# A change to a kernel

A Trainium2 kernel in raw Bass. Each change is traced through the code before it is run; then its result is given, and at the end why.

## The inputs

From the reference program:

~~~python
kernel_name = 'mk_conv_preact_d2_conv_nchw1024_r2_dc38d5'
_drawn_inputs = setup_inputs
def setup_inputs(seed: int=0):
    np.random.seed(seed)
    _w = jnp.asarray
    def _rec_inputs():
        import jax
        import jax.numpy as jnp
        _gk = jax.random.key(seed)
        x = -0.000125 + 0.9999 * jax.random.normal(jax.random.fold_in(_gk, 1), (8, 512, 32, 32), jnp.float32)
        return x
    x = _rec_inputs()
    def _L0_conv_setup():
        import jax, jax.numpy as jnp
        import numpy as np
        CS = 5
        PAD = CS // 2
        EPS = 1e-12
        key = jax.random.key(seed)
        k1, k2, k3 = jax.random.split(key, 3)
        B, C, H, W = (8, 512, 32, 32)
        OC, INC = (512, C + CS * CS)
        feature = jax.random.normal(k1, (B, C, H, W), dtype=jnp.float32)
        conv_w = jax.random.normal(k2, (OC, INC), dtype=jnp.float32) * 0.02
        conv_b = jax.random.normal(k3, (OC,), dtype=jnp.float32) * 0.02
        return {'feature': feature, 'conv_w': conv_w, 'conv_b': conv_b}
    _L0_conv_all = _L0_conv_setup()
    _L0_conv_in = {k: v for k, v in _L0_conv_all.items() if k in ('conv_w', 'conv_b')}
    del _L0_conv_all
    def _L1_conv_setup():
        import jax, jax.numpy as jnp
        import numpy as np
        K = 5
        PAD = K // 2
        EPS = 1e-12
        key = jax.random.key(seed)
        k1, k2, k3 = jax.random.split(key, 3)
        b, c, h, w = (8, 512, 32, 32)
        out_ch = 512
        feature = jax.random.normal(k1, (b, c, h, w), dtype=jnp.float32)
        conv_w = jax.random.normal(k2, (out_ch, c + K * K), dtype=jnp.float32) * 0.02
        conv_b = jax.random.normal(k3, (out_ch,), dtype=jnp.float32) * 0.02
        return {'feature': feature, 'conv_w': conv_w, 'conv_b': conv_b}
    _L1_conv_all = _L1_conv_setup()
    _L1_conv_in = {k: v for k, v in _L1_conv_all.items() if k in ('conv_w', 'conv_b')}
    del _L1_conv_all
    return {'x': x, 'L0_conv_conv_w': _L0_conv_in['conv_w'], 'L0_conv_conv_b': _L0_conv_in['conv_b'], 'L1_conv_conv_w': _L1_conv_in['conv_w'], 'L1_conv_conv_b': _L1_conv_in['conv_b']}
def setup_inputs(seed=0):
    import zlib
    import numpy as np
    out = dict(_drawn_inputs(seed))
    spreads = {}
    factors = {'L0_conv_conv_b': 4.569, 'L1_conv_conv_b': 4.788}
    for name, (base, spread) in spreads.items():
        noise = np.random.default_rng([zlib.crc32(name.encode()), seed]).standard_normal(out[name].shape)
        drawn = base * np.exp(spread * noise) if base else spread * noise
        out[name] = jnp.asarray(drawn.astype(out[name].dtype))
    for name, factor in factors.items():
        out[name] = (out[name] * factor).astype(out[name].dtype)
    return out
~~~

## The kernel

This version passes the check below. Parts that the changes do not touch are left out, as marked.

~~~python
from contextlib import ExitStack
import concourse.bass as bass
from concourse import mybir
ALU = mybir.AluOpType
ACT = mybir.ActivationFunctionType
AX = mybir.AxisListType
F32 = mybir.dt.float32
F16 = mybir.dt.float16
I32 = mybir.dt.int32
P = 128
HALF = 512
BATCHES, LAYERS = 8, 2
UNITS = BATCHES * LAYERS
TEAM = 4
RING = 4
XRING = 5
V_SCALE = 256.0
W_SCALE = 1024.0
def unit_layer(u):
    return u // TEAM % LAYERS
def unit_batch(u):
    return u // (LAYERS * TEAM) * TEAM + u % TEAM
ORDER = [(unit_layer(u), unit_batch(u)) for u in range(UNITS)]
assert sorted(ORDER) == [(l, b) for l in range(LAYERS) for b in range(BATCHES)]
def build(nc, x, w0, b0, w1, b1, out):
    B, C, HI, WI = x.shape
    PIX = HI * WI
    KT = C // P
    CI = w0.shape[1]
    S = 5
    R = S // 2
    NS = S * S
    GROUP = C // 32
    TR, TC = 8, 16
    DOWN, ACROSS = HI // TR, WI // TC
    BLOCKS = DOWN * ACROSS
    BR, BC = TR + 2 * R, TC + 2 * R
    BAND = BR * BC
    PAIRS = DOWN
    REACH = 2 * R * BC + S
    CENTRE = R * BC + R
    SPAN = HALF // WI
    PW = WI + 2 * R
    PSZ = PW * (HI + 2 * R)
    RN_ROW = NS
    BACK = NS + 1
    NROWS = BACK + NS
    HALVES = 2
    FOLD = BLOCKS // HALVES
    H_PART = 64
    FRAME = (HI // HALVES + 2 * R) * PW
    HALF_PSZ = PSZ // HALVES
    QUARTERS = 4
    QROWS = HI // QUARTERS
    QPIX = QROWS * WI
    QRUN = QROWS * PW
    QPARTS = NS * QUARTERS
    B_PITCH = PSZ
    A_PITCH = S * (B_PITCH + PW) - 1
    ROWS_SZ = (NS + 1) * PSZ + S * A_PITCH
    WL_PITCH = BLOCKS * BAND + 4
    HL_PITCH = TC * (WL_PITCH + 1) - BC
    GSZ = TR * HL_PITCH + TC
    HELD = TC + R
    GROUPS = 2 * KT
    BANKS = 5
    BN = 6
# ... lines 68 to 73 left out
    with ctx:
        def sb(name, shape, dt):
            return ctx.enter_context(nc.sbuf_tensor(name, shape, dt))
        def ps(name, shape, dt):
            return ctx.enter_context(nc.psum_tensor(name, shape, dt))
        def sem(name):
            return ctx.enter_context(nc.semaphore(name))
        band_dram = nc.dram_tensor("band_dram", (2, GSZ), F32)
        rows_dram = nc.dram_tensor("rows_dram", (2, ROWS_SZ), F32)
# ... lines 83 to 102 left out
        ident = sb("ident", [P, P], F32)
# ... lines 104 to 119 left out
        wup = sb("wup", [P, LAYERS, KT], F32)
# ... lines 121 to 123 left out
        w_raw = [a[:, 0:KT * CI].rearrange("p (t n) -> p t n", t=KT) for a in (
            w_raw0,
            xs[:, XRING - 1, :, :].rearrange("p t n -> p (t n)"))]
        conv_ps = ps("conv_ps", [P, BANKS, HALF], F32)
        gram_ps = ps("gram_ps", [P, 2, HALF], F32)
        turn_ps = ps("turn_ps", [P, HALF], F32)
        const_step = sem("const_step")
        w_in = [[sem(f"w_in{l}_{m}") for m in range(KT)] for l in range(LAYERS)]
        bias_in = [sem(f"bias_in{l}") for l in range(LAYERS)]
        x_in = [[sem(f"x_in{q}_{t}") for t in range(KT)] for q in range(XRING)]
        x_out = [sem(f"x_out{t}") for t in range(KT)]
        w_step = sem("w_step")
        w_scaled = sem("w_scaled")
        w_scaled_act = sem("w_scaled_act")
        w_turned = sem("w_turned")
        w_high = sem("w_high")
# ... lines 140 to 165 left out
        CONSTS = 10
        BN_STEPS = KT + KT + 2
        GN_STEPS = 11
        RN_STEPS = 8
        CORR_STEPS = 5
        VOL_PARTS = 3
        W_STEPS = KT + 5
        W_HIGHS = KT + 2
        W_LOWS = KT + 1
        def wait(eng, s, value):
            if value > 0:
                eng.wait_ge(s, value)
        def ring_slot(b):
            return b % XRING
        def valid(u):
            return 0 <= u < UNITS
        def image(a):
            return a.rearrange("p (h w) -> p h w", w=WI)
        def framed(a):
            return a.rearrange("p (h w) -> p h w", w=PW)
        def held_rows(p):
            return max(p * TR - R, 0), min((p + 1) * TR + R, HI)
        def gram_at(u, p):
            return conv_ps[:, p, :] if u == 0 else gram_ps[:, p % 2, :]
        def w_turned_at(l, n):
            if l == 0:
                return gram_ps[:, n % KT, :] if n % KT < 2 else conv_ps[:, 6 - n, :]
            return gram_ps[:, n % 2, :]
        def conv_turn(u, g):
            return (GROUPS - 2) * u + min(g, BANKS)
        def conv_at(u, g):
            if g in IN_GRAM:
                return gram_ps[:, g - BANKS, :]
            return conv_ps[:, (conv_turn(u, g) + PAIRS) % BANKS, :]
        def bank_user(u, g):
            u, g = divmod(conv_turn(u, g) - BANKS, GROUPS - 2)
            return GROUPS * u + (g if g < BANKS else GROUPS - 1)
        def turn_at(k):
            return 3 if k < 7 else 4
        def held(u):
            return 6 if u < 6 else 4
        def v2_at(u, t):
            return w_raw0[:, (t - 2) * PIX:(t - 1) * PIX] if u < 2 and t >= 2 else v2[:, t % 2, :]
        def v2_free(u, t):
            if u < 2:
                return KT * (u - 1) + t + 1
            return KT + t + 1 if u == 2 and t < 2 else KT * u + t - 1
        STEADY = 3
        SLOTS = UNITS + 1
        NORM_AT = 2
        W1_MAX_SLOT, W1_SLOT = 2, 3
        W1_AT = {4: (0, 1), 5: (2, 3), 6: (4,)}
        V2_ON_POOL = (0, 1, 2)
        EARLY = 2
        WARM = 22
        IN_GRAM = (BANKS, BANKS + 1)
        def first_group(k):
            return min(max(7 * k - 1, GROUPS * (k - 1)), GROUPS * UNITS)
        def group_of(k, j):
            i = first_group(k) + j
            return divmod(i, GROUPS) if i < first_group(k + 1) else None
        def views_of_rows(eng, k):
            eng.wait_ge(rows_out, 64 * (k + 1))
            wait(eng, corr_step, CORR_STEPS * k)
            arrived = mirror_in if k >= EARLY else first_mirror_in
            base = k % 2 * ROWS_SZ
            run = QRUN - 2 * R
            quarters = [QRUN, QUARTERS]
            eng.dma_start(mirror[:, 0:run],
                           bass.AP(rows_dram, base + (NS + 1) * PSZ, [[B_PITCH + PW, NS], quarters, [1, run]])
                           ).then_inc(arrived, 16)
            eng.dma_start(rn_own[:, 0:run],
                           bass.AP(rows_dram, base + RN_ROW * PSZ + R * PW + R, [[0, NS], quarters, [1, run]])
                           ).then_inc(arrived, 16)
            eng.dma_start(own[:, 0:run],
                           bass.AP(rows_dram, base + R * PW + R, [[PSZ, NS], quarters, [1, run]])
                           ).then_inc(arrived, 16)
        def views_of_lengths(eng, k):
            eng.wait_ge(rows_out, 64 * (k + 1))
            wait(eng, corr_step, CORR_STEPS * k)
            run = QRUN - 2 * R
            for c in range(QUARTERS):
                eng.dma_start(rn_far[c:QPARTS:QUARTERS, 0:run],
                               bass.AP(rows_dram, k % 2 * ROWS_SZ + RN_ROW * PSZ + c * QRUN, [[1, S], [PW, S], [1, run]])
                               ).then_inc(mirror_in, 16)
        def volume_in(eng, k):
            eng.wait_ge(corr_step, CORR_STEPS * (k + 1))
            wait(eng, conv, GROUPS * (k - 1))
            for at, part in ((0, 0), (32, 1), (64, 0)):
                eng.dma_start(vol[at:at + NS, k % 2, :].rearrange("s (q n) -> s q n", q=QUARTERS),
                               corr_h[:, part, :]).then_inc(vol_in, 16)
        def wait_views(eng, k):
            if k < EARLY:
                eng.wait_ge(first_mirror_in, 16 * 3 * (k + 1))
            eng.wait_ge(mirror_in, 16 * (QUARTERS * (k + 1) + 3 * max(k + 1 - EARLY, 0)))
        block = ctx.enter_context(nc.Block())
        @block.sync
        def _(sp):
            def load(b):
                for t in range(KT):
                    sp.dma_start(xs[:, ring_slot(b), t, :], x_v[b, :, t, :]).then_inc(x_in[ring_slot(b)][t], 16)
            def load_weights(l):
                for m in range(KT):
                    sp.dma_start(w_raw[l][:, m, :], weights[l][m * P:(m + 1) * P, :]).then_inc(w_in[l][m], 16)
            def load_bias(l):
                with nc.allow_non_contiguous_dma(reason="512 bias values, once"):
                    sp.dma_start(bias[:, l, :], biases[l].rearrange("(t p) -> p t", p=P)).then_inc(bias_in[l], 16)
            def tiles_out(u, tiles):
                if valid(u) and unit_layer(u) == 1:
                    b = unit_batch(u)
                    for t in tiles:
                        sp.wait_ge(x_sum, GROUPS * u + 2 * t + 2)
                        sp.dma_start(out_v[b, :, t, :], xs[:, ring_slot(b), t, :]).then_inc(x_out[t], 16)
            def tiles_in(u):
                b = unit_batch(u) + XRING if valid(u) and unit_layer(u) == 1 else BATCHES
                if b < BATCHES:
                    for t in range(KT):
                        sp.wait_ge(x_out[t], 16 * (b - XRING + 1))
                        sp.dma_start(xs[:, ring_slot(b), t, :], x_v[b, :, t, :]).then_inc(x_in[ring_slot(b)][t], 16)
# ... lines 285 to 297 left out
            def rows_to_dram(k):
                sp.wait_ge(rows_a, k + 1)
                wait(sp, corr_step, CORR_STEPS * (k - 1))
                base = k % 2 * ROWS_SZ
                for h in range(HALVES):
                    top = base + h * HALF_PSZ
                    at, n = h * H_PART, slice(h * (FRAME - HALF_PSZ), h * (FRAME - HALF_PSZ) + HALF_PSZ)
                    sp.dma_start(bass.AP(rows_dram, top, [[PSZ, NS + 1], [1, HALF_PSZ]]),
                                 rows[at:at + NS + 1, n]).then_inc(rows_out, 16)
                    sp.dma_start(bass.AP(rows_dram, top + (NS + 1) * PSZ, [[A_PITCH, S], [B_PITCH, S], [1, HALF_PSZ]]),
                                 rows[at + BACK:at + NROWS, n]).then_inc(rows_out, 16)
# ... lines 309 to 326 left out
            for k in range(STEADY, SLOTS):
# ... lines 328 to 333 left out
                tiles_out(k - 1, (0,))
                if k == W1_SLOT:
                    sp.wait_ge(w_turned, LAYERS * (KT + 1))
                    load(TEAM)
# ... lines 338 to 341 left out
        def _(pool):
            pool.memset(avg[:, :], 1.0 / GROUP).then_inc(const_step, 1)
            pool.memset(ident[:, :], 0.0).then_inc(const_step, 1)
            pool.wait_ge(const_step, 2)
            avg_v = avg[:, :].rearrange("p (g c) -> p g c", c=GROUP)
            pool.affine_select(out=avg_v, in_=avg_v, compare_op=ALU.is_ge, fill=0.0, base=0,
                               pattern=[[-GROUP, P // GROUP], [0, GROUP]], channel_multiplier=1
                               ).then_inc(const_step, 1)
            pool.affine_select(out=ident[:, :], in_=ident[:, :], compare_op=ALU.not_equal, fill=1.0, base=0,
                               pattern=[[-1, P]], channel_multiplier=1).then_inc(const_step, 1)
            pool.wait_ge(const_step, 4)
            pool.affine_select(out=avg_v, in_=avg_v, compare_op=ALU.is_ge, fill=0.0, base=GROUP - 1,
                               pattern=[[GROUP, P // GROUP], [0, GROUP]], channel_multiplier=-1
                               ).then_inc(const_step, 1)
            pool.memset(rows[:, :], 0.0).then_inc(const_step, 1)
            pool.memset(band[:, :, :], 0.0).then_inc(const_step, 1)
            pool.memset(vol[:, :, :], 0.0).then_inc(const_step, 1)
            pool.memset(wvol[:, :, :], 0.0).then_inc(const_step, 1)
            pool.memset(nbr[:, :, NROWS:H_PART], 0.0).then_inc(const_step, 1)
            def scaled_weights(l):
                pool.wait_ge(w_step, W_STEPS * (l + 1))
                for m in range(KT if l else 2):
                    pool.tensor_scalar(w_raw[l][:, m, :], w_raw[l][:, m, :], wup[:, l, m:m + 1], 1.0,
                                       ALU.mult, ALU.mult).then_inc(w_scaled, 1)
            def half_weights(l):
                for t in range(KT):
                    pool.wait_ge(w_high, W_HIGHS * l + t + 1)
                    pool.tensor_scalar(whh[:, l, t, :], wh[:, l, t, :], 0.5, 1.0, ALU.mult, ALU.mult
                                       ).then_inc(w_half, 1)
            def double_tiles(u, tiles):
                pool.wait_ge(gn_step, GN_STEPS * (u + 1))
                for t in tiles:
                    wait(pool, low, v2_free(u, t))
                    pool.tensor_scalar(v2_at(u, t), xs[:, ring_slot(unit_batch(u)), t, :],
                                       affine[:, 1, 0, t:t + 1], affine[:, 1, 1, t:t + 1], ALU.mult, ALU.add
                                       ).then_inc(twice, 1)
            scaled_weights(0)
            double_tiles(0, range(KT))
            double_tiles(1, range(KT))
            views_of_lengths(pool, 0)
            volume_in(pool, 0)
            double_tiles(2, range(KT))
            views_of_lengths(pool, 1)
            volume_in(pool, 1)
            for k in range(EARLY, UNITS):
                if k == W1_MAX_SLOT:
                    scaled_weights(1)
                if k == W1_SLOT:
                    half_weights(1)
                views_of_rows(pool, k)
                views_of_lengths(pool, k)
                volume_in(pool, k)
        @block.tensor
        def _(pe):
            pe.wait_ge(const_step, CONSTS)
            def average(u):
                pe.wait_ge(bn_step, BN_STEPS * (u + 1))
                if u > 1:
                    pe.wait_ge(rows_a, u - 1)
                pe.matmul(turn_ps[:, 0:2 * KT], avg[:, :], mv[:, :, :].rearrange("p t s -> p (t s)"),
                          start=True, stop=True).then_inc(group_avg, 1)
            def product(u, p, c, t, part):
                r0, r1 = held_rows(p)
                c0 = 0 if c == 0 else WI - HELD
                at = c * HALF // 2
                return pe.matmul(gram_at(u, p)[:, at:at + HELD * (r1 - r0)],
                                 strips[:, t, c, p * P:(p + 1) * P],
                                 image(opnd[:, u % RING, part, t, :])[:, r0:r1, c0:c0 + HELD],
                                 start=(t == 0 and part == 0 and (u > 0 or c == 0)),
                                 stop=(t == KT - 1 and part == 1 and (u > 0 or c == 1)))
            def first_products():
                for t in range(KT):
                    pe.wait_ge(high, t + 1)
                    pe.wait_ge(stripped, t + 1)
                    pe.wait_ge(low, t + 1)
                    for p in range(PAIRS):
                        for c in range(ACROSS):
                            for part in range(2):
                                last = product(0, p, c, t, part)
                        if t == KT - 1:
                            last.then_inc(gram, 1)
            def products(u, p):
                if p == 0:
                    pe.wait_ge(high, KT * (u + 1))
                    pe.wait_ge(low, KT * (u + 1))
                    pe.wait_ge(stripped, KT * (u + 1))
                pe.wait_ge(band_sb, PAIRS * u + p - 1)
                if u > 1 and p < 2:
                    pe.wait_ge(relu, GROUPS * (u - 2) + BANKS + p + 1)
                if u == W1_SLOT + 1:
                    pe.wait_ge(w_low, W_LOWS * LAYERS)
                for c in range(ACROSS):
                    for t in range(KT):
                        for part in range(2):
                            last = product(u, p, c, t, part)
                last.then_inc(gram, 1)
            def turn_weights(l, n):
                pe.wait_ge(w_scaled_act, 2)
                pe.wait_ge(w_scaled, KT * l + 2)
                bank = w_turned_at(l, n)
                if l == 0 and n == KT:
                    pe.wait_ge(w_low, 1)
                if l == 1:
                    pe.wait_ge(relu, GROUPS * (W1_SLOT - 1) + BANKS + 2)
                if l == 1:
                    pe.wait_ge(band_sb, PAIRS * (W1_SLOT + 1))
                    pe.wait_ge(w_low, W_LOWS + max(n - 1, 0))
                for m in range(KT):
                    cols = slice(n * P, (n + 1) * P) if n < KT else slice(C, CI)
                    last = pe.transpose(bank[0:cols.stop - cols.start, m * P:(m + 1) * P],
                                        w_raw[l][:, m, cols], ident[:, :])
                last.then_inc(w_turned, 1)
            def turn(u):
                pe.wait_ge(rn_step, RN_STEPS * (u + 1))
                pe.wait_ge(gn_step, GN_STEPS * min(u + 1, UNITS - 1) + 1)
                both = nbr[:, :, :].rearrange("p (i h) n -> p i (h n)", h=HALVES)
                for i in range(FOLD):
                    at = i % ACROSS * TC
                    last = pe.transpose(image(turn_ps[0:H_PART + NROWS, :])[:, i // ACROSS * TR:(i // ACROSS + 1) * TR,
                                                                              at:at + TC],
                                        both[:, i, 0:H_PART + NROWS], ident[:, :])
                last.then_inc(turned, 1)
            def channels(u, g):
                l, m, n = unit_layer(u), g // 2, g % 2
                if g in IN_GRAM:
                    wait(pe, band_sb, PAIRS * min(u + 2, UNITS) - 2 + g - BANKS + 1)
                    wait(pe, relu, GROUPS * (u - 1) + g + 1)
                else:
                    wait(pe, relu, bank_user(u, g) + 1)
                if u == 0 and g < BANKS:
                    wait(pe, band_sb, g)
                for t in range(KT):
                    for w, part in ((wh, 0), (wl, 0), (whh, 1)):
                        pe.matmul(conv_at(u, g), w[:, l, t, m * P:(m + 1) * P],
                                  opnd[:, u % RING, part, t, n * HALF:(n + 1) * HALF],
                                  start=(t == 0 and w is wh), stop=False)
            def volume(u, g):
                l, m, n = unit_layer(u), g // 2, g % 2
                if g == 0:
                    pe.wait_ge(vol_in, 16 * VOL_PARTS * (u + 1))
                    if u == 0:
                        pe.wait_ge(w_low, W_LOWS)
                        pe.wait_ge(w_high, W_HIGHS)
                pe.matmul(conv_at(u, g), wvol[0:96, l, m * P:(m + 1) * P],
                          vol[0:96, u % 2, n * HALF:(n + 1) * HALF], start=False, stop=True).then_inc(conv, 1)
            def volumes(u, g):
                if g == held(u):
                    for h in range(g):
                        volume(u, h)
                if g >= held(u):
                    volume(u, g)
            def whole_group(u, g):
                channels(u, g)
                volumes(u, g)
            for n in range(KT + 1):
                turn_weights(0, n)
            average(0)
            pe.wait_ge(gn_step, 1)
            for i in range(WARM):
                pe.matmul(turn_ps[:, :], vol[:, 0, 0:P], vol[:, 1, 0:HALF], start=True, stop=True)
            pe.wait_ge(w_low, KT)
            pe.wait_ge(w_half, KT)
            first_products()
            for g in range(2):
                channels(0, g)
            average(1)
            for g in range(2, 4):
                channels(0, g)
            turn(0)
            channels(0, 4)
            for p in range(PAIRS):
                products(1, p)
            whole_group(0, 5)
            whole_group(0, 6)
            average(2)
            whole_group(0, 7)
            for g in range(2):
                channels(1, g)
            turn(1)
            for g in range(2, 4):
                channels(1, g)
            for p in range(PAIRS):
                products(2, p)
                if p == 1:
                    average(3)
            whole_group(1, 4)
            whole_group(1, 5)
            whole_group(1, 6)
            whole_group(1, 7)
            whole_group(2, 0)
            turn(2)
            for g in range(1, 4):
                whole_group(2, g)
            for k in range(STEADY, SLOTS):
                if valid(k):
                    for p in range(PAIRS):
                        products(k, p)
                        if p == 1 and valid(k + 1):
                            average(k + 1)
                for j in range(GROUPS):
                    for n in W1_AT.get(j, ()) if k == W1_SLOT else ():
                        turn_weights(1, n)
                    job = group_of(k, j)
# ... lines 545 to 547 left out
                    if u == TEAM and g == 0:
                        pe.wait_ge(w_low, W_LOWS * LAYERS)
                        pe.wait_ge(w_half, KT * LAYERS)
                    channels(u, g)
                    if j == turn_at(k) and valid(k):
                        turn(k)
                    volumes(u, g)
        @block.scalar
        def _(act):
            act.wait_ge(const_step, CONSTS)
            act.activation(carrier[:, 0:1], ident[:, 0:1], ACT.Sqrt)
            def high_weights(l, n):
                act.wait_ge(w_turned, (KT + 1) * l + n + 1)
                if n < KT:
                    act.activation(wh[:, l, n, :], w_turned_at(l, n), ACT.Copy).then_inc(w_high, 1)
                    if l == 0:
                        act.wait_ge(w_high, n + 1)
                        act.activation(whh[:, l, n, :], wh[:, l, n, :], ACT.Copy, scale=0.5).then_inc(w_half, 1)
                    return
                for at in (0, 32):
                    act.activation(wvol[at:at + NS, l, :], w_turned_at(l, n)[0:NS, :], ACT.Copy
                                   ).then_inc(w_high, 1)
            def deviations(u):
                act.wait_ge(gn_step, GN_STEPS * u + 4)
                act.activation(gstd[:, :], gvar[:, :], ACT.Sqrt).then_inc(gn_root, 1)
            def norm_tile(u, t):
                if t == 0:
                    act.wait_ge(gn_step, GN_STEPS * (u + 1))
                act.activation(opnd[:, u % RING, 0, t, :], xs[:, ring_slot(unit_batch(u)), t, :], ACT.Identity,
                               bias=affine[:, 0, 1, t:t + 1], scale=affine[:, 0, 0, t:t + 1]).then_inc(high, 1)
            def double_tile(u, t):
                wait(act, low, v2_free(u, t))
                act.activation(v2_at(u, t), xs[:, ring_slot(unit_batch(u)), t, :], ACT.Identity,
                               bias=affine[:, 1, 1, t:t + 1], scale=affine[:, 1, 0, t:t + 1]).then_inc(twice, 1)
            def band_out_of_psum(u, p):
                act.wait_ge(gram, PAIRS * u + p + 1)
                if p == 0:
                    wait(act, band_out, 16 * PAIRS * u)
                r0, r1 = held_rows(p)
                bp, gp = band[:, p, :], gram_at(u, p)
                dst = bass.AP(bp.tensor, bp.offset + (r0 - (p * TR - R)) * BC + R,
                              [list(bp.ap[0]), [BAND - R, ACROSS], [BC, r1 - r0], [1, HELD]])
                src = bass.AP(gp.tensor, gp.offset,
                              [list(gp.ap[0]), [HALF // 2, ACROSS], [HELD, r1 - r0], [1, HELD]])
                act.activation(dst, src, ACT.Copy).then_inc(band_sb, 1)
            def lengths(u):
                act.wait_ge(rn_step, RN_STEPS * u + 1)
                act.activation(nrm[:, :], nsq[:, :], ACT.Sqrt).then_inc(rn_root, 1)
            def rows_out_of_psum(u):
                act.wait_ge(turned, u + 1)
                wait(act, rows_out, 64 * u)
                act.activation(framed(rows[:, :])[:, R:R + HI // HALVES, R:R + WI],
                               image(turn_ps[0:H_PART + NROWS, :]), ACT.Copy).then_inc(rows_a, 1)
            def rectified(u, g):
                l, m = unit_layer(u), g // 2
                if g == 0:
                    act.wait_ge(bias_in[l], 16)
                act.wait_ge(conv, GROUPS * u + g + 1)
                wait(act, x_sum, GROUPS * u + g - 1)
                act.activation(act_out[:, g % 2, :], conv_at(u, g), ACT.Relu,
                               bias=bias[:, l, m:m + 1], scale=wdown[:, l, m:m + 1]).then_inc(relu, 1)
            act.wait_ge(w_step, W_STEPS)
            for m in range(2, KT):
                act.activation(w_raw[0][:, m, :], w_raw[0][:, m, :], ACT.Copy, scale=wup[:, 0, m:m + 1]
                               ).then_inc(w_scaled_act, 1)
            for n in range(KT + 1):
                high_weights(0, n)
            deviations(0)
            for t in range(KT):
                norm_tile(0, t)
            for p in range(PAIRS):
                band_out_of_psum(0, p)
            deviations(1)
            norm_tile(1, 0)
            lengths(0)
            for t in range(1, KT):
                norm_tile(1, t)
            rows_out_of_psum(0)
            for p in range(PAIRS):
                band_out_of_psum(1, p)
            for g in range(3):
                rectified(0, g)
            deviations(2)
            rectified(0, 3)
            norm_tile(2, 0)
            lengths(1)
            rectified(0, 4)
            norm_tile(2, 1)
            rectified(0, 5)
            norm_tile(2, 2)
            rectified(0, 6)
            norm_tile(2, 3)
            rectified(0, 7)
            rows_out_of_psum(1)
            for p in range(PAIRS):
                band_out_of_psum(2, p)
            deviations(3)
            norm_tile(3, 0)
            double_tile(3, 0)
            for g in range(5):
                rectified(1, g)
            norm_tile(3, 1)
            double_tile(3, 1)
            rectified(1, 5)
            lengths(2)
            norm_tile(3, 2)
            double_tile(3, 2)
            rectified(1, 6)
            rows_out_of_psum(2)
            norm_tile(3, 3)
            double_tile(3, 3)
            rectified(1, 7)
            for k in range(STEADY, SLOTS):
                if valid(k):
                    band_out_of_psum(k, 0)
                    if valid(k + 1):
                        deviations(k + 1)
                    band_out_of_psum(k, 1)
                    if valid(k + 1):
                        norm_tile(k + 1, 0)
                    band_out_of_psum(k, 2)
                    band_out_of_psum(k, 3)
                    if valid(k + 1):
                        double_tile(k + 1, 0)
                        norm_tile(k + 1, 1)
                        double_tile(k + 1, 1)
                for j in range(GROUPS):
                    for n in W1_AT.get(j, ()) if k == W1_SLOT else ():
                        high_weights(1, n)
                    if j in (1, 2) and valid(k + 1):
                        norm_tile(k + 1, j + 1)
                        double_tile(k + 1, j + 1)
                    if j == NORM_AT and valid(k):
                        lengths(k)
                    if j == turn_at(k) and valid(k):
                        rows_out_of_psum(k)
                    job = group_of(k, j)
                    if job is not None:
                        u, g = job
                        if g == held(u):
                            for h in range(g):
                                rectified(u, h)
                        if g >= held(u):
                            rectified(u, g)
        @block.vector
        def _(dve):
            def stats_tile(u, t):
                b = unit_batch(u)
                if unit_layer(u) == 0:
                    dve.wait_ge(x_in[ring_slot(b)][t], 16 * (b // XRING + 1))
                else:
                    dve.wait_ge(x_sum, GROUPS * (u - TEAM) + 2 * t + 2)
                for h in range(2):
                    last = dve.bn_stats(stats[:, t, h, :], xs[:, ring_slot(b), t, h * HALF:(h + 1) * HALF])
                last.then_inc(bn_step, 1)
            def stats_done(u):
                base = BN_STEPS * u
                wait(dve, group_avg, u)
                dve.wait_ge(bn_step, base + KT)
                for t in range(KT):
                    dve.bn_aggr(mv[:, t, :], stats[:, t, :, :].rearrange("p h s -> p (h s)")).then_inc(bn_step, 1)
                dve.wait_ge(bn_step, base + 2 * KT)
                dve.tensor_tensor(gtmp[:, :], mv[:, :, 0], mv[:, :, 0], ALU.mult).then_inc(bn_step, 1)
                dve.wait_ge(bn_step, base + 2 * KT + 1)
                dve.tensor_tensor(mv[:, :, 1], mv[:, :, 1], gtmp[:, :], ALU.add).then_inc(bn_step, 1)
            def unit_affine(u):
                base = GN_STEPS * u
                dve.wait_ge(group_avg, u + 1)
                dve.tensor_copy(gmv[:, :, :].rearrange("p t s -> p (t s)"), turn_ps[:, 0:2 * KT]
                                ).then_inc(gn_step, 1)
                dve.wait_ge(gn_step, base + 1)
                dve.tensor_tensor(gtmp[:, :], gmv[:, :, 0], gmv[:, :, 0], ALU.mult).then_inc(gn_step, 1)
                dve.wait_ge(gn_step, base + 2)
                dve.tensor_tensor(gvar[:, :], gmv[:, :, 1], gtmp[:, :], ALU.subtract).then_inc(gn_step, 1)
                dve.wait_ge(gn_step, base + 3)
                dve.tensor_scalar(gvar[:, :], gvar[:, :], 0.0, 1e-5, ALU.max, ALU.add).then_inc(gn_step, 1)
                dve.wait_ge(gn_root, u + 1)
                dve.reciprocal(grs[:, :], gstd[:, :]).then_inc(gn_step, 1)
                dve.wait_ge(gn_step, base + 5)
                dve.tensor_tensor(gtmp[:, :], grs[:, :], grs[:, :], ALU.mult).then_inc(gn_step, 1)
                dve.wait_ge(gn_step, base + 6)
                dve.tensor_tensor(gtmp[:, :], gtmp[:, :], gvar[:, :], ALU.mult).then_inc(gn_step, 1)
                dve.wait_ge(gn_step, base + 7)
                dve.tensor_scalar(gtmp[:, :], gtmp[:, :], -0.5, 1.5, ALU.mult, ALU.add).then_inc(gn_step, 1)
                dve.wait_ge(gn_step, base + 8)
                wait(dve, high, KT * u)
                dve.scalar_tensor_tensor(out=affine[:, 0, 0, :], in0=grs[:, :], scalar=V_SCALE, in1=gtmp[:, :],
                                         op0=ALU.mult, op1=ALU.mult).then_inc(gn_step, 1)
                dve.wait_ge(gn_step, base + 9)
                dve.scalar_tensor_tensor(out=affine[:, 0, 1, :], in0=gmv[:, :, 0], scalar=-1.0,
                                         in1=affine[:, 0, 0, :], op0=ALU.mult, op1=ALU.mult).then_inc(gn_step, 1)
                dve.wait_ge(gn_step, base + 10)
                dve.tensor_scalar(affine[:, 1, :, :], affine[:, 0, :, :], 2.0, None, ALU.mult).then_inc(gn_step, 1)
            def low_tile(u, t):
                dve.wait_ge(high, KT * u + t + 1)
                dve.wait_ge(twice, KT * u + t + 1)
                dve.scalar_tensor_tensor(out=opnd[:, u % RING, 1, t, :], in0=opnd[:, u % RING, 0, t, :], scalar=-2.0,
                                         in1=v2_at(u, t), op0=ALU.mult, op1=ALU.add).then_inc(low, 1)
            def strip_tile(u, t):
                wait(dve, gram, PAIRS * u)
                dve.wait_ge(high, KT * u + t + 1)
                dve.tensor_copy(strips[:, t, :, :].rearrange("p c (h w) -> p c h w", w=TC),
                                opnd[:, u % RING, 0, t, :].rearrange("p (h c w) -> p c h w", c=ACROSS, w=TC)
                                ).then_inc(stripped, 1)
            def correlation(k):
                base = CORR_STEPS * k
                o, m, far, near = (framed(a[:, :])[:, :, 0:WI] for a in (own, mirror, rn_far, rn_own))
                total = image(corr[:, :])
                wait_views(dve, k)
                dve.tensor_tensor(m, m, near, ALU.mult).then_inc(corr_step, 1)
                dve.tensor_tensor(o, o, far, ALU.mult).then_inc(corr_step, 1)
                dve.wait_ge(corr_step, base + 2)
                dve.tensor_tensor(total, o, m, ALU.add).then_inc(corr_step, 1)
                dve.wait_ge(corr_step, base + 3)
                wait(dve, vol_in, 16 * VOL_PARTS * k)
                dve.tensor_scalar(corr_h[:, 0, :], corr[:, :], V_SCALE / 2, None, ALU.mult).then_inc(corr_step, 1)
                dve.wait_ge(corr_step, base + 4)
                dve.scalar_tensor_tensor(out=corr_h[:, 1, :], in0=corr[:, :], scalar=V_SCALE / 2,
                                         in1=corr_h[:, 0, :], op0=ALU.mult, op1=ALU.subtract).then_inc(corr_step, 1)
            def neighbours(k):
                base = RN_STEPS * k
                dve.wait_ge(skew_in, 32 * (k + 1))
                dve.tensor_scalar(nsq[:, :], skew[:, :, CENTRE], (V_SCALE * 1e-12) ** 2, None, ALU.max
                                  ).then_inc(rn_step, 1)
                dve.wait_ge(rn_root, k + 1)
                dve.reciprocal(rn0[:, :], nrm[:, :]).then_inc(rn_step, 1)
                dve.wait_ge(rn_step, base + 2)
                dve.tensor_tensor(rtmp[:, :], rn0[:, :], rn0[:, :], ALU.mult).then_inc(rn_step, 1)
                dve.wait_ge(rn_step, base + 3)
                dve.tensor_tensor(rtmp[:, :], rtmp[:, :], nsq[:, :], ALU.mult).then_inc(rn_step, 1)
                dve.wait_ge(rn_step, base + 4)
                dve.tensor_scalar(rtmp[:, :], rtmp[:, :], -0.5, 1.5, ALU.mult, ALU.add).then_inc(rn_step, 1)
                dve.wait_ge(rn_step, base + 5)
                wait(dve, turned, k)
                dve.tensor_tensor(nbr[:, :, RN_ROW], rn0[:, :], rtmp[:, :], ALU.mult).then_inc(rn_step, 1)
                dve.wait_ge(rn_step, base + 6)
                sk, n = skew[:, :, :], nbr[:, :, :]
                scale = bass.AP(n.tensor, n.offset + RN_ROW, [list(n.ap[0]), [H_PART, BLOCKS], [0, S], [0, S]])
                for at, first, step_ in ((0, 0, 1), (BACK, REACH - 1, -1)):
                    src = bass.AP(sk.tensor, sk.offset + first,
                                  [list(sk.ap[0]), [REACH, BLOCKS], [step_, S], [step_ * BC, S]])
                    dst = bass.AP(n.tensor, n.offset + at, [list(n.ap[0]), [H_PART, BLOCKS], [S, S], [1, S]])
                    dve.tensor_tensor(dst, src, scale, ALU.mult).then_inc(rn_step, 1)
            def scale_weights(l):
                base = W_STEPS * l
                for m in range(KT):
                    dve.wait_ge(w_in[l][m], 16)
                    dve.tensor_reduce(wmax[:, l, m:m + 1], w_raw[l][:, m, :], AX.X, ALU.max,
                                      apply_absolute_value=True).then_inc(w_step, 1)
                dve.wait_ge(w_step, base + KT)
                dve.tensor_scalar(wmax[:, l, :], wmax[:, l, :], 2.0 ** -100, 2.0 ** 100, ALU.max, ALU.min
                                  ).then_inc(w_step, 1)
                dve.wait_ge(w_step, base + KT + 1)
                bits = wmax[:, l, :].bitcast(I32)
                dve.tensor_scalar(bits, bits, 0x7F800000, None, ALU.bitwise_and).then_inc(w_step, 1)
                dve.wait_ge(w_step, base + KT + 2)
                dve.tensor_scalar(wmax[:, l, :], wmax[:, l, :], 1.0 / W_SCALE, None, ALU.mult).then_inc(w_step, 1)
                dve.wait_ge(w_step, base + KT + 3)
                dve.reciprocal(wup[:, l, :], wmax[:, l, :]).then_inc(w_step, 1)
                dve.tensor_scalar(wdown[:, l, :], wmax[:, l, :], 1.0 / V_SCALE, None, ALU.mult).then_inc(w_step, 1)
            def low_weights(l, n):
                if n < KT:
                    dve.wait_ge(w_high, W_HIGHS * l + n + 1)
                    dve.tensor_tensor(wl[:, l, n, :], w_turned_at(l, n), wh[:, l, n, :], ALU.subtract
                                      ).then_inc(w_low, 1)
                    return
                dve.wait_ge(w_high, W_HIGHS * (l + 1))
                dve.tensor_tensor(wvol[64:64 + NS, l, :], w_turned_at(l, n)[0:NS, :], wvol[0:NS, l, :],
                                  ALU.subtract).then_inc(w_low, 1)
            def added(u, g):
                m, n = g // 2, g % 2
                xt = xs[:, ring_slot(unit_batch(u)), m, n * HALF:(n + 1) * HALF]
                dve.wait_ge(relu, GROUPS * u + g + 1)
                dve.tensor_tensor(xt, xt, act_out[:, g % 2, :], ALU.add).then_inc(x_sum, 1)
            scale_weights(0)
            stats_tile(0, 0)
            stats_tile(0, 1)
            low_weights(0, 0)
            stats_tile(0, 2)
            stats_tile(0, 3)
            stats_done(0)
            low_weights(0, 1)
            unit_affine(0)
            low_weights(0, 2)
            low_weights(0, 3)
            for t in range(KT):
                strip_tile(0, t)
                low_tile(0, t)
            low_weights(0, KT)
            for t in range(KT):
                stats_tile(1, t)
            stats_done(1)
            unit_affine(1)
            neighbours(0)
            for t in range(KT):
                strip_tile(1, t)
                low_tile(1, t)
            for t in range(KT):
                stats_tile(2, t)
            stats_done(2)
            correlation(0)
            for t in range(KT):
                stats_tile(3, t)
            for g in range(2):
                added(0, g)
            unit_affine(2)
            stats_done(3)
            added(0, 2)
            added(0, 3)
            neighbours(1)
            for t in range(KT):
                strip_tile(2, t)
                low_tile(2, t)
                added(0, 4 + t)
            scale_weights(1)
            correlation(1)
            unit_affine(3)
            for g in range(3):
                added(1, g)
            strip_tile(3, 0)
            low_tile(3, 0)
            for g in range(3, 5):
                added(1, g)
            neighbours(2)
            strip_tile(3, 1)
            low_tile(3, 1)
            added(1, 5)
            strip_tile(3, 2)
            low_tile(3, 2)
            added(1, 6)
            strip_tile(3, 3)
            low_tile(3, 3)
            added(1, 7)
            for t in range(KT):
                stats_tile(4, t)
            stats_done(4)
            for k in range(STEADY, SLOTS):
                if valid(k + 1):
                    unit_affine(k + 1)
                if valid(k - 1):
                    correlation(k - 1)
# ... lines 889 to 892 left out
                for j in range(GROUPS):
                    for n in W1_AT.get(j, ()) if k == W1_SLOT else ():
                        low_weights(1, n)
                    if j == NORM_AT and valid(k):
# ... lines 897 to 902 left out
                    if valid(k + 2):
                        for t in {4: (0, 1), 5: (2,), 6: (3,)}.get(j, ()):
                            stats_tile(k + 2, t)
                        if j == 6:
                            stats_done(k + 2)
                    job = group_of(k, j)
                    if job is not None:
                        u, g = job
                        if g == held(u):
                            for h in range(g):
                                added(u, h)
                        if g >= held(u):
                            added(u, g)
_INS = ['x', 'L0_conv_conv_w', 'L0_conv_conv_b', 'L1_conv_conv_w', 'L1_conv_conv_b']
def kernel(**inputs):
# ... lines 918 to 923 left out
    for name in _INS:
        a = _np.ascontiguousarray(inputs[name])
        arrays[f"in_{name}_dram"] = a
        args.append(nc.dram_tensor(f"in_{name}_dram", a.shape, _mybir.dt.from_np(a.dtype), kind="ExternalInput").ap())
    x = arrays["in_x_dram"]
    out = nc.dram_tensor("out_0_dram", x.shape, _mybir.dt.from_np(x.dtype), kind="ExternalOutput").ap()
    build(nc, *args, out)
    r = _run(nc, [arrays], core_ids=[0])
    return r.results[0]["out_0_dram"]
~~~

## The check

Each version is built for the chip and then run in the instruction-level simulator with its race detector on. The run must end, and the outputs must be finite and agree with the reference within bounds. A version can fail by a data race, a semaphore race, a deadlock, NaN or inf, wrong values, a read of memory that it has not written, or a refusal by the build. The simulator fills memory that was never written with NaN and refuses most reads of bytes that still belong to an earlier tile.

## Change 1, to the kernel above

~~~diff
--- before.py
+++ after.py
@@ -375,6 +375,7 @@
                     pool.tensor_scalar(v2_at(u, t), xs[:, ring_slot(unit_batch(u)), t, :],
                                        affine[:, 1, 0, t:t + 1], affine[:, 1, 1, t:t + 1], ALU.mult, ALU.add
                                        ).then_inc(twice, 1)
+            pool.tensor_tensor(ident[:, 0:4], ident[:, 0:4], ident[:, 4:8], ALU.mult).then_inc(const_step, 1)
             scaled_weights(0)
             double_tiles(0, range(KT))
             double_tiles(1, range(KT))
~~~

### Trace

1. The diff has one hunk. In the Pool program, between `double_tiles` and the call `scaled_weights(0)`, it adds `pool.tensor_tensor(ident[:, 0:4], ident[:, 0:4], ident[:, 4:8], ALU.mult).then_inc(const_step, 1)`. It touches SBUF buffer `ident` ([128, 128], F32), columns 0 to 7, and semaphore `const_step`. No PSUM bank, slot or shape changes.

2. Legality. All three operands are F32 in SBUF, shape [128, 4], starting at partition 0 and at byte offsets 0 and 16. GpSimd may run an elementwise multiply on SBUF. Output and first input are the same bytes element for element, and the second input is disjoint. Space does not grow. No build refusal follows.

3. Who writes columns 0:8 first? `pool.memset(ident[:, :], 0.0)` is increment 2, and the `affine_select` that puts ones on the diagonal is increment 4. Pool then executes `pool.wait_ge(const_step, 4)` before the second select on `avg_v`. The new instruction comes later on the same queue, so its inputs are complete and written. No NaN enters here.

4. Count of `const_step`. Memset `avg` 1, memset `ident` 2, select `avg` 3, select `ident` 4, second select `avg` 5, memsets `rows` 6, `band` 7, `vol` 8, `wvol` 9, `nbr` 10. That equals `CONSTS = 10`. The new multiply is increment 11, and `CONSTS` is not altered.

5. Can a wait for 10 be met by a mixed set of increments? All eleven come from Pool. The Trainium skill's page on PSUM states that the GpSimdE queue is strict FIFO, and its GPSIMD page says an instruction completes once all eight cores are done. Read that way, the tenth increment is that of the `nbr` memset, and 10 does not cover the multiply. The page on GPSIMD also says a core may start the next instruction before other cores finish, so the multiply may even be under way at 10. A semaphore-race report is possible but is the weaker reading.

6. Who reads `ident` after a wait for only 10? ScalarE begins with `act.wait_ge(const_step, CONSTS)` and then `act.activation(carrier[:, 0:1], ident[:, 0:1], ACT.Sqrt)`. The read covers column 0 on 128 partitions; the multiply writes columns 0 to 3 on the same partitions. Does anything else stand between them? The printed ScalarE program has no other wait before that activation; its next one is `act.wait_ge(w_step, W_STEPS)`, after it. Pool does not wait on ScalarE before the multiply either. The write and the read are therefore unordered in both directions, and both become ready around increment 10.

7. PE also waits only for `pe.wait_ge(const_step, CONSTS)`, but its first use of `ident` is in `turn_weights(0, 0)`, behind `pe.wait_ge(w_scaled, KT * l + 2)`, which is 2 for l = 0. Those two increments come from `scaled_weights(0)`, queued on Pool after the multiply. With completion in queue order the transposes come after the write, so this pair closes on that path.

8. What values would the transposes then see? On partition i, `ident` has its one at column i. For partitions 0 to 3, columns 4:8 are zero; for partitions 4 to 7, columns 0:4 are zero; elsewhere both are zero. Every product is 0, so columns 0 to 3 of `ident` become entirely zero.

9. Effect: a transpose is `in.T @ identity`, so output columns 0 to 3 of each 128-column block are zero. In `turn_weights` those are output channels 0 to 3 of every block m, for l = 0 and l = 1. In `turn` they are pixels' rows 0 to 3 of the fold. A finite but wrong result would follow were the run to reach the comparison.

10. Deadlock: `const_step` waits are `wait_ge` of 2, 4 and 10, and a larger final count blocks none of the printed ones.

11. Weighing. The unordered ScalarE read against the Pool write of `ident[:, 0:1]` exists on every schedule and occurs at the start of the run. The zeroed columns are also certain but show only in the final comparison. The race detector should stop the version first, with a data race on `ident`.

Verdict before the run: it fails with a data race (chance of passing: 2 in 100).

### Result

The version failed with a data race.

~~~text
RaceCondition: Single-core race (core 0)
READ(ident) without proper synchronization with prior op WRITE(ident) which is Pool instruction #16, but this READ is only synchronized with Pool instructions through #15.
Prior Instruction I-487 :  PL TensorTensor out=[dt.float32@ident_set:[[128, 128], [1, 4]]] in=[dt.float32@ident_set:[[128, 128], [1, 4]], dt.float32@ident_set+4:[[128, 128], [1, 4]]] op=AluOpType.mult  update:S[const_step]++1
Current Instruction I-4033 : ACT Activation wait:S[const_step]>=10 out=[dt.float32@carrier_set:[[1, 128], [1, 1]]] in=[dt.float32@ident_set:[[128, 128], [1, 1]], 0, 1, 0] func=ActivationFunctionType.Sqrt 
~~~

## Trying a fix

Step 6 found it: Activation I-4033 waits for `const_step` 10, Pool instructions through #15, while I-487, Pool #16, supplies increment 11. `CONSTS` must count it. Step 8's zeroed identity columns also need mending; multiplying columns 0 to 3 by themselves keeps the ones and zeros.

~~~diff
--- before.py
+++ after.py
@@ -164,5 +164,5 @@
         relu = sem("relu")
         x_sum = sem("x_sum")
-        CONSTS = 10
+        CONSTS = 11
         BN_STEPS = KT + KT + 2
         GN_STEPS = 11
@@ -376,5 +376,5 @@
                                        affine[:, 1, 0, t:t + 1], affine[:, 1, 1, t:t + 1], ALU.mult, ALU.add
                                        ).then_inc(twice, 1)
-            pool.tensor_tensor(ident[:, 0:4], ident[:, 0:4], ident[:, 4:8], ALU.mult).then_inc(const_step, 1)
+            pool.tensor_tensor(ident[:, 0:4], ident[:, 0:4], ident[:, 0:4], ALU.mult).then_inc(const_step, 1)
             scaled_weights(0)
             double_tiles(0, range(KT))
~~~

With `CONSTS = 11`, the ScalarE and PE waits need all eleven Pool increments, so every read of `ident` follows the multiply. Pool waits for neither engine before it, so no cycle arises. The squares leave 1.0 and 0.0 exact, and the select that wrote them is covered by Pool's wait for 4. The risk left is a use of the count in lines not shown, likely also through `CONSTS` and then harmless. Chance of passing: 95 in 100.

The patched version passed the check.

The run confirms the raised count and the squared columns together; neither was run alone, nor was the patched version run on a chip. It cures the race but gives up `ident[:, 4:8]` as an input, so the multiply no longer changes values. Keeping `CONSTS = 10` and letting only ScalarE wait for `CONSTS + 1` would order the reported read as well, since PE's transposes already follow the multiply through their wait for `w_scaled`; that version was not run.

"every read of `ident`" is too wide: Pool's select reads it earlier. "likely also through `CONSTS`" guesses at left-out lines.

## Why change 1 failed

A wait by itself does not cover an instruction that the engine issues after the increments it counts, as Pool's multiply comes after the ten; the rule comes from the message and the code. Before the change, every printed `ident` write was among the first ten increments, so the wait for `CONSTS` protected them.

The second fault has its own rule: a transpose against an identity copies a column only where that column keeps its one.

On a chip the read is equally unordered, but its value goes to `carrier`, for which no reader is printed, so harm from this pair is unclear. Separately, the code shows the multiply, as first added, zeroing columns 0 to 3 before the transposes, which would spoil values on any schedule (not run).

The trace in hindsight. Step 6 decided the case, with step 4's count behind it.

Step 9 is false in "pixels' rows 0 to 3 of the fold": each transpose output of 128 columns is viewed as 8 rows of 16, so zeroed columns 0 to 3 are the first four pixels of row 0 in each block.

Step 5 left a semaphore-race report open; the checker reported a data race. The second fault of steps 8 and 9, the zeroed identity, was not reached by the first run, and the patched version removes it before any run could show it. No deciding step rested on a left-out line.

To carry over. When an instruction that writes a shared constant is added after a setup phase counted by a semaphore, compare its increment number with the count that readers on other engines wait for, or find another wait that puts them after the write, as `w_scaled` does for PE, and check separately that the constant keeps the values its readers need.
